# A change to a kernel

A Trainium2 kernel in raw Bass. Each change is traced through the code before it is run; then its result is given, and at the end why.

## The inputs

From the reference program:

~~~python
kernel_name = 'mk_hybrid_d1_jaxref_r8_90fca9'
~~~

The reference program's inputs, by name, type and shape:

~~~text
L0_attn_a_x: float32 [4, 1024, 128]
L0_attn_a_omega_proj_w: float32 [2016, 128]
L0_attn_a_omega_proj_b: float32 [2016]
L0_attn_a_omega_out_w: float32 [128, 64]
L0_attn_a_omega_out_b: float32 [128]
L0_attn_a_vq_proj_in_w: float32 [64, 128]
L0_attn_a_vq_proj_in_b: float32 [64]
L0_attn_a_vq_proj_out_w: float32 [128, 64]
L0_attn_a_vq_proj_out_b: float32 [128]
L0_attn_a_codebook: float32 [32, 64]
L0_attn_a_omega_mix: float32 []
L0_attn_a_vq_mix: float32 []
L0_attn_a_norm_w: float32 [128]
L0_attn_b_Wq: float32 [16, 8, 128]
L0_attn_b_bq: float32 [16, 8]
L0_attn_b_Wk: float32 [16, 8, 128]
L0_attn_b_bk: float32 [16, 8]
L0_attn_b_Wv: float32 [16, 8, 128]
L0_attn_b_bv: float32 [16, 8]
L0_attn_b_Wo: float32 [128, 128]
L0_attn_b_bo: float32 [128]
L0_ffn_router_w: float32 [8, 128]
L0_ffn_w1: float32 [8, 128, 256]
L0_ffn_w2: float32 [8, 256, 128]
~~~

## The kernel

This version passes the check below. Parts that the changes do not touch are left out, as marked.

~~~python
from contextlib import ExitStack
import concourse.bass as bass
from concourse import mybir
ALU = mybir.AluOpType
ACT = mybir.ActivationFunctionType
AX = mybir.AxisListType
F32 = mybir.dt.float32
F32R = mybir.dt.float32r
I32 = mybir.dt.int32
U32 = mybir.dt.uint32
P = 128
B, L, D = 4, 1024, 128
TPB = L // P
BLK = 512
NBLK = B * L // BLK
TPK = BLK // P
LNA = 4
RMA = 2
OD = 64
VD, VC = 64, 32
E, HID = 8, 256
CH = HID // P
H, DH = 16, 8
HG = 4
NG = H // HG
RB = 32
STEPS = 2 * TPB
BSTEPS = NG * STEPS
LN_EPS, RMS_EPS, NORM_EPS = 1e-5, 1e-6, 1e-12
RSQRT_MAGIC = 1597463007.0
OMEGA_HALF = OD * OD // 2
C_ID, C_NMQ, C_NMK, C_IOTA, C_ONE, C_END = 0, 128, 129, 130, 162, 163
def ds(start, n):
    return bass.ds(start, n)
class Chain:
    def __init__(self, eng, sem):
        self.eng, self.sem, self.n, self.base = eng, sem, 0, 0
    def __call__(self, ins):
        self.n += 1
        ins.then_inc(self.sem, 1)
        self.eng.wait_ge(self.sem, self.base + self.n)
    def enter(self, rounds_done, per_round):
        self.base, self.n0 = rounds_done * per_round, self.n
    def leave(self, rounds, per_round):
        assert self.n - self.n0 == per_round, (self.n - self.n0, per_round)
        self.base, self.n = 0, self.n0 + rounds * per_round
FFN_CHAIN = 23
ATT_CHAIN = 44
def hybrid_layer(nc, a, out):
    ctx = ExitStack()
    with ctx:
        def sb(name, shape, dt=F32):
            return ctx.enter_context(nc.sbuf_tensor(name, shape, dt))
        def ps(name, shape, dt=F32):
            return ctx.enter_context(nc.psum_tensor(name, shape, dt))
        def sem(name):
            return ctx.enter_context(nc.semaphore(name))
# ... lines 58 to 64 left out
        Q = sb("Q", [P, NG, L], F32R)
        PB = sb("PB", [P, 2, HG, BLK])
        SC = sb("SC", [P, 4096])
        VH = sb("VH", [P, 2048])
# ... lines 69 to 84 left out
        small = sb("small", [P, 64])
        ones = sb("ones", [P, P])
        wexp = sb("wexp", [P, TPK * E])
        hb = sb("hb", [P, TPK, D])
# ... lines 89 to 92 left out
        relu_b, sq_b = PB[:, 0], PB[:, 1]
        hTa = PB[:].rearrange("p a j n -> p (a j n)")
        w_om = SC[:]
        ob = SC[:, 0:1024].rearrange("p (t c) -> p t c", c=P)
        oT2 = SC[:, 1024:2048]
        MX = SC[:, 2048:2560].rearrange("p (t c) -> p t c", c=P)
        accS = SC[:, 2560:3072]
        qf = SC[:, 3072:4096].rearrange("p (u n) -> p u n", u=2)
        tA = SC[:, 0:1024].rearrange("p (u n) -> p u n", u=2)
        sqA = SC[:, 1024:1536]
        w2f = w2s[:].rearrange("p k d -> p (k d)")
        hbA = w2f.rearrange("p (r t d) -> p r t d", r=LNA, d=D)
# ... lines 105 to 134 left out
        Wouth = vgf[0:OD, 1408:1536]
        Mg = SC[:, 1536:2048].rearrange("p (b d) -> p b d", b=B)
        wpi = vgf[:, 1536:1600]
        wpo = vgf[0:VD, 1600:1728]
        code = vgf[0:VC, 1728:1792]
        coden = vgf[0:VC, 1792:1856]
        bpb = vgf[0:B, 1856:1920]
        crow = SC[:, 2048:2560].rearrange("p (b d) -> p b d", b=B)
        row = lgT[0:1, :].rearrange("p (k d) -> p k d", k=4)
        cbrow = vgf[0:1, 1920:2048]
# ... lines 145 to 154 left out
        sc4 = sb("sc4", [B, VC])
        m84 = sb("m84", [B, 8])
        ix4 = sb("ix4", [B, 8], U32)
        if4 = sb("if4", [B, 1])
        oh = sb("oh", [B, VC])
        ohT = sb("ohT", [VC, B])
        pad = sb("pad", [1, 1])
        bvc = sb("bvc", [P, 1])
        mix = small[:, 0:1]
        vqm = small[:, 1:2]
        six = ps("six", [P, 6, BLK])
        big, s1 = six[:, 0:4], six[:, 4:6]
        se = six[:, 0:2]
        sl = six[:, 0:HG]
        sm = six[:, 2:6].rearrange("p (r a) n -> p r (a n)", a=2)
        acc = ps("acc", [P, BLK])
        misc = ps("misc", [P, BLK])
        S = {n: sem(n) for n in (
            "x0_loaded", "x1_loaded", "x2_loaded", "x3_loaded", "cst_loaded", "w1_loaded", "w2_loaded",
            "wom_loaded", "vq_loaded", "attw_loaded", "wqk_loaded", "ub_loaded", "bu0_loaded", "bu1_loaded",
            "dve_step", "h_ready", "lnt_done", "ht_ready", "hlo_ready",
            "w1_split", "rw_split", "wqk_split", "km_zeroed", "pool_zeroed", "fills_done",
            "hm_ready", "vqp_done", "par_done", "par_taken", "ubt_done", "nn_ready", "om_done", "om_taken",
            "cn_ready", "cnt_done", "cnt_taken", "vsc_done", "oh_ready", "oht_done", "oht_taken", "code_done",
            "vq_ready", "crow_done", "crow_ready", "mg_ready", "cb_ready", "cbr_done", "cbr_taken", "cbb_done",
            "cbb_ready", "a2_done", "a2_sq", "t_ready", "x1_ready",
            "router_done", "lgt_stored", "lg_done", "lg_taken", "d_ready", "ed_ready",
            "hid_done", "relu_done", "sqv_done", "sqa_done", "y_done", "comb_done",
            "s2_done", "s1_done", "pv_done", "exp_done", "max_done", "acc_stored",
            "qkp_done", "qkp_taken", "qk_split", "km_stored", "mx_ready", "mxt_done", "q_shifted",
            "ot_done", "o_normed", "obt_done", "obt_stored", "wo_done", "x_added", "x_biased",
            "v_done", "v_stored", "vg_ready", "out_stored", "mx_zeroed")}
        G_ = S.__getitem__
        x_loaded = [G_(f"x{b}_loaded") for b in range(B)]
        block = ctx.enter_context(nc.Block())
        def ln_count(kind, n):
            return NBLK * kind + n + 1
        def bank_a1(n):
            return misc[:] if n % 2 == 0 else acc[:]
        @block.sync
        def _(sp):
            xv = a["x"].rearrange("b (p i) d -> p b (i d)", p=P)
            for b in range(B):
                sp.dma_start(x[:, b * L:(b + 1) * L], xv[:, b, :]).then_inc(x_loaded[b], 16)
                if b == 0:
                    sp.dma_start(cst[:], a["cst"]).then_inc(G_("cst_loaded"), 16)
            sp.dma_start(w1f.rearrange("p (e h) -> p e h", e=E),
                         a["w1"].rearrange("e d h -> d e h")).then_inc(G_("w1_loaded"), 16)
            sp.dma_start(w_om, a["w_om"]).then_inc(G_("wom_loaded"), 16)
            for dst, src in ((Wout, a["woutT"]), (wpi, a["wpiT"]), (wpo, a["wpoT"]), (code, a["cb"]),
                             (row[0:1, 0, :], a["bpo"]), (row[0:1, 1, :], a["bout"]), (row[0:1, 2, :], a["bo"]),
                             (bpc[:], a["bpi"].rearrange("a n -> n a")), (bpb, a["bpi"].broadcast_to([B, VD])),
                             (mix, a["mix"].broadcast_to([P, 1])), (vqm, a["vqm"].broadcast_to([P, 1])),
                             (nwb[:], a["nw"].broadcast_to([P, D])), (bvc[:], a["bv"].rearrange("a n -> n a"))):
                sp.dma_start(dst, src).then_inc(G_("vq_loaded"), 16)
            for dst, src in ((wqf[:, 0:NG * P], a["wqs"]), (wqf[:, NG * P:2 * NG * P], a["wks"]),
                             (rwf[:], a["rwT"])):
                sp.dma_start(dst, src).then_inc(G_("wqk_loaded"), 16)
            for dst, src in ((wvT[:], a["wvT"]), (woT[:], a["woT"]), (bqk[:, 0:NG], a["bqs"]),
                             (bqk[:, NG:2 * NG], a["bks"])):
                sp.dma_start(dst, src).then_inc(G_("attw_loaded"), 16)
            for hv in range(2):
                if hv == 0:
                    sp.wait_ge(G_("w1_split"), 2)
                else:
                    sp.wait_ge(G_("lnt_done"), NBLK)
                sp.dma_start(par_buf[hv][32:32 + B, :], a["b_om"][:, hv * OMEGA_HALF:(hv + 1) * OMEGA_HALF]
                             .broadcast_to([B, OMEGA_HALF])).then_inc(G_(f"bu{hv}_loaded"), 16)
            for hv in range(2):
                sp.wait_ge(G_("par_taken"), 4 * (hv + 1))
                for b in range(B):
                    sp.dma_start(Ub[hv * 32:(hv + 1) * 32, b, :],
                                 par_buf[hv][b:b + 1, :].rearrange("o (i j) -> o i j", j=OD)
                                 ).then_inc(G_("ub_loaded"), 16)
            sp.wait_ge(G_("ub_loaded"), 32 * B)
            sp.dma_start(w2s[:], a["w2"].rearrange("e (c h) d -> h (e c) d", c=CH)).then_inc(G_("w2_loaded"), 16)
            def spread_keys(done, g):
                for half in range(2):
                    sp.wait_ge(G_("qk_split"), 4 * done + 2 * half + 1)
                    for j in range(HG):
                        sp.dma_start(Km[RB * j:RB * (j + 1), g, j, half * BLK:(half + 1) * BLK].bitcast(F32),
                                     Kst[RB * j:RB * (j + 1), :].bitcast(F32)).then_inc(G_("km_stored"), 16)
            sp.wait_ge(G_("km_zeroed"), 1)
            spread_keys(0, 0)
            spread_keys(1, 1)
            with sp.Fori(0, B - 1) as b:
                for g in range(NG):
                    spread_keys(4 * b + g + 2, (g + 2) % NG)
            spread_keys(4 * (B - 1) + 2, 2)
            spread_keys(4 * (B - 1) + 3, 3)
            ov = out.rearrange("b (p u i) d -> p b u (i d)", p=P, u=2)
            with sp.Fori(0, B) as b:
                for u in range(2):
                    sp.wait_ge(G_("comb_done"), E * (NBLK + 2 * b + u + 1))
                    sp.dma_start(ov[:, ds(b, 1), u, :], x[:, ds(b * L + u * BLK, BLK)]
                                 .rearrange("p (o n) -> p o n", o=1)).then_inc(G_("out_stored"), 16)
            sp.wait_ge(G_("out_stored"), 16 * NBLK)
        @block.gpsimd
        def _(pl):
            pl.memset(ones[:], 1.0).then_inc(G_("fills_done"), 1)
            pl.wait_ge(G_("cst_loaded"), 16)
            pl.wait_ge(G_("w1_loaded"), 16)
            pl.tensor_copy(w1h[:], w1f).then_inc(G_("w1_split"), 1)
            pl.wait_ge(G_("w1_split"), 1)
            pl.tensor_tensor(w1l[:], w1f, w1h[:].bitcast(F32), ALU.subtract).then_inc(G_("w1_split"), 1)
            pl.wait_ge(G_("wqk_loaded"), 48)
            pl.tensor_copy(rwh[:], rwf[:]).then_inc(G_("rw_split"), 1)
            pl.wait_ge(G_("rw_split"), 1)
            pl.tensor_tensor(rwl[:], rwf[:], rwh[:].bitcast(F32), ALU.subtract).then_inc(G_("rw_split"), 1)
            for g in range(NG):
                ins = pl.memset(Km[:, g].bitcast(F32), 0.0)
            ins.then_inc(G_("km_zeroed"), 1)
            def residual_add(n):
                pl.wait_ge(G_("t_ready"), n + 1)
                pl.tensor_tensor(x[:, n * BLK:(n + 1) * BLK], x[:, n * BLK:(n + 1) * BLK], tA[:, n % 2, :],
                                 ALU.add).then_inc(G_("x1_ready"), 1)
            def low_part(kind, n):
                m = NBLK * (kind - 1) + n + 1
                pl.wait_ge(G_("ht_ready"), ln_count(kind, n))
                pl.tensor_tensor(hTl[:, ds((n % 4) * BLK, BLK)], hf_block(n), hTh[:, ds((n % 4) * BLK, BLK)]
                                 .bitcast(F32), ALU.subtract).then_inc(G_("hlo_ready"), 1)
                return m
            def hf_block(n):
                return VH[:, ds(1024 + (n % 2) * BLK, BLK)]
            for n in range(NBLK):
                residual_add(n)
                if n == NBLK - RMA - 1:
                    low_part(1, 0)
            low_part(1, 1)
            wq4 = wqf.rearrange("p (a g c) -> p a g c", a=2, g=NG)
            for s, (hi, lo) in enumerate(((wqh, wql), (wkh, wkl))):
                pl.tensor_copy(hi[:], wq4[:, s]).then_inc(G_("wqk_split"), 1)
                pl.wait_ge(G_("wqk_split"), 2 * s + 1)
                pl.tensor_tensor(lo[:], wq4[:, s], hi[:].bitcast(F32), ALU.subtract).then_inc(G_("wqk_split"), 1)
            pl.wait_ge(G_("wqk_split"), 4)
            pl.memset(Vg[:], 0.0).then_inc(G_("pool_zeroed"), 1)
            pl.memset(MX, 0.0).then_inc(G_("mx_zeroed"), 1)
            pl.wait_ge(G_("pool_zeroed"), 1)
            pl.memset(Vg[:, :, :, :, DH:DH + 1], 1.0).then_inc(G_("pool_zeroed"), 1)
            with pl.Fori(2, NBLK) as n:
                low_part(1, n)
            def bias_block(n):
                pl.wait_ge(G_("h_ready"), ln_count(2, n))
                xb = x[:, ds(n * BLK, BLK)].rearrange("p (t c) -> p t c", c=D)
                pl.tensor_tensor(xb, xb, cbb[:].rearrange("p (o c) -> p o c", o=1).broadcast_to([P, TPK, D]),
                                 ALU.add).then_inc(G_("x_biased"), 1)
            def group_values(g):
                v = Vst.rearrange("p (t h d) -> p t h d", t=TPB, d=DH)[:, :, HG * g:HG * (g + 1), :]
                pl.tensor_tensor(Vg[:, g % 2, :, :, 0:DH], v, one.broadcast_to([P, TPB, HG, DH]), ALU.mult).then_inc(G_("vg_ready"), 1)
            low_part(2, 0)
            low_part(2, 1)
            pl.wait_ge(G_("v_stored"), 2)
            pl.wait_ge(G_("pool_zeroed"), 2)
            group_values(0)
            pl.wait_ge(G_("cbb_ready"), 1)
            bias_block(0)
            bias_block(1)
            def attention_batch(b, last):
                group_values(1)
                if not last:
                    for u in range(2):
                        low_part(2, 2 * b + 2 + u)
                        bias_block(2 * b + 2 + u)
                for g in (2, 3):
                    pl.wait_ge(G_("pv_done"), BSTEPS * b + STEPS * (g - 1))
                    group_values(g)
                if not last:
                    pl.wait_ge(G_("v_stored"), 2 * b + 4)
                    pl.wait_ge(G_("pv_done"), BSTEPS * b + STEPS * 3)
                    group_values(0)
                if not last:
                    pl.wait_ge(G_("pv_done"), BSTEPS * b + BSTEPS)
            with pl.Fori(0, B - 1) as b:
                attention_batch(b, False)
            attention_batch(B - 1, True)
            low_part(3, 0)
            with pl.Fori(1, NBLK) as n:
                low_part(3, n)
        @block.scalar
        def _(act):
            def ht_out(kind, n, guard=None):
                act.wait_ge(G_("lnt_done"), ln_count(kind, n))
                if guard is not None:
                    act.wait_ge(*guard)
                act.activation(VH[:, ds(1024 + (n % 2) * BLK, BLK)], misc[:], ACT.Copy)
                act.activation(hTh[:, ds((n % 4) * BLK, BLK)], misc[:], ACT.Copy).then_inc(G_("ht_ready"), 1)
            for n in range(NBLK):
                act.wait_ge(G_("lnt_done"), ln_count(0, n))
                act.activation(hTa[:, n * BLK:(n + 1) * BLK], bank_a1(n), ACT.Copy,
                               accum_out=hsum[:, n:n + 1]).then_inc(G_("ht_ready"), 1)
            for n in range(NBLK):
                act.wait_ge(G_("a2_done"), n + 1)
                if n:
                    act.wait_ge(G_("a2_sq"), n)
                for i in range(TPK):
                    ins = act.activation(sqA[:, i * D:(i + 1) * D], big[:, n % 4, i * P:(i + 1) * P], ACT.Square,
                                         accum_out=ssq[:, n * TPK + i:n * TPK + i + 1])
                ins.then_inc(G_("a2_sq"), 1)
                if n == NBLK - RMA - 1:
                    act.wait_ge(G_("ub_loaded"), 32 * B)
                    ht_out(1, 0)
            def lo_free(kind, n):
                return G_("hlo_ready"), NBLK * (kind - 1) + n - 1
            def experts_block(f, n, last, beside=None):
                N = NBLK * f + n
                act.wait_ge(G_("router_done"), N + 1)
                act.activation(lgT[:], s1[0:E, 0, :], ACT.Copy).then_inc(G_("lgt_stored"), 1)
                for e in range(E):
                    for c in range(CH):
                        q = CH * e + c
                        act.wait_ge(G_("hid_done"), CH * E * N + q + 1)
                        if c == 0 and not (f == 0 and n_is(n, 0) and e < 2):
                            act.wait_ge(G_("sqv_done"), E * N + e - 1)
                        act.activation(relu_b[:, q % 4, :], big[:, q % 2, :], ACT.Relu
                                       ).then_inc(G_("relu_done"), 1)
                    act.wait_ge(G_("relu_done"), CH * E * N + CH * e + 2)
                    if not (f == 0 and n_is(n, 0) and e < 2):
                        act.wait_ge(G_("y_done"), E * N + e - 1)
                    act.activation(sq_b[:, 2 * (e % 2) + 1, :], relu_b[:, (CH * e + 1) % 4, :], ACT.Square
                                   ).then_inc(G_("sqa_done"), 1)
                    if e == 1:
                        act.wait_ge(G_("d_ready"), N + 1)
                        act.activation(ed[:], dd[:], ACT.Exp).then_inc(G_("ed_ready"), 1)
                    if e == 6 and not last:
                        ht_out(2 * f + 1, n + 1, lo_free(2 * f + 1, n + 1))
                    if beside:
                        beside(e)
            def n_is(n, v):
                return isinstance(n, int) and n == v
            def experts(f):
                experts_block(f, 0, False, attention_end if f else None)
                with act.Fori(1, NBLK - 1) as n:
                    experts_block(f, n, False)
                experts_block(f, NBLK - 1, True, None if f else attention_start)
            def attention_start(e):
                if e == 0:
                    act.wait_ge(G_("attw_loaded"), 64)
                    act.activation(bqs, bqk[:, 0:NG], ACT.Copy, scale=DH ** -0.5).then_inc(G_("cb_ready"), 1)
                    act.wait_ge(G_("cb_ready"), 1)
                elif e in (1, 5):
                    ht_out(2, e // 5)
                elif e in (3, 4, 7):
                    proj_out(0, {3: 0, 4: 1, 7: 2}[e], 0)
            def attention_end(e):
                if e in (2, 3):
                    output_rows(B - 1, e - 2)
            def proj_out(count, task, g):
                act.wait_ge(G_("qkp_done"), count + task + 1)
                if not (isinstance(count, int) and count + task < 1):
                    act.wait_ge(G_("qk_split"), count + task)
                bias = bqs[:, g:g + 1] if task % 2 else bqk[:, NG + g:NG + g + 1]
                scale = DH ** -0.5 if task % 2 else 1.0
                act.activation(qf[:, task % 2, :], misc[:], ACT.Identity, bias=bias, scale=scale)
                act.activation(tr[:], misc[:], ACT.Identity, bias=bias, scale=scale
                               ).then_inc(G_("qkp_taken"), 1)
            def v_out(count, r):
                act.wait_ge(G_("v_done"), count + r + 1)
                act.activation(Vst[:, r * BLK:(r + 1) * BLK], misc[:], ACT.Copy).then_inc(G_("v_stored"), 1)
# ... lines 413 to 419 left out
            def output_rows(b, r):
                act.wait_ge(G_("obt_done"), 2 * b + r + 1)
                act.activation(oT2[:, r * BLK:(r + 1) * BLK], misc[:], ACT.Copy).then_inc(G_("obt_stored"), 1)
            def attention_batch(b, first, last):
                for k in range(BSTEPS):
                    g, kk = divmod(k, STEPS)
                    for j in range(HG):
                        act.wait_ge(G_("s2_done"), HG * (BSTEPS * b + k) + j + 1)
                        if j == 0 and not (first and k < 2):
                            act.wait_ge(G_("pv_done"), BSTEPS * b + k - 1)
                        scores = sl[:, j, :] if last and g == NG - 1 else se[:, j % 2, :]
                        act.activation(PB[:, k % 2, j, :], scores, ACT.Exp).then_inc(G_("exp_done"), 1)
                    if kk in (0, 8) and k > 0:
# ... lines 433 to 443 left out
                    if not last and g in (0, 1) and kk == 14:
                        ht_out(2, 2 * b + 2 + g, (G_("hlo_ready"), NBLK + 2 * b + 1 + g))
                    if last and g == 3 and kk == 9:
                        ht_out(3, 0, (G_("v_done"), 2 * B))
            def acc_out(b, i, first=False):
                act.wait_ge(G_("pv_done"), BSTEPS * b + 8 * (i + 1))
                if not (first and i == 0):
                    act.wait_ge(G_("ot_done"), 8 * b + i)
                act.activation(accS, acc[:], ACT.Copy).then_inc(G_("acc_stored"), 1)
            attention_batch(0, True, False)
            with act.Fori(1, B - 1) as b:
# ... lines 455 to 459 left out
        def _(dve):
            link = Chain(dve, G_("dve_step"))
            def rsqrt(v, y, t):
                yi = y.bitcast(I32)
                link(dve.tensor_scalar(yi, v.bitcast(I32), 1, None, ALU.arith_shift_right))
                link(dve.tensor_scalar(yi, yi, -1.0, RSQRT_MAGIC, ALU.mult, ALU.add))
                for _ in range(3):
                    link(dve.tensor_tensor(t, y, y, ALU.mult))
                    link(dve.scalar_tensor_tensor(out=t, in0=t, scalar=-0.5, in1=v, op0=ALU.mult, op1=ALU.mult))
                    link(dve.scalar_tensor_tensor(out=y, in0=t, scalar=1.5, in1=y, op0=ALU.add, op1=ALU.mult))
            def ln_stats(n, tiles=TPK):
                for i in range(tiles):
                    ins = dve.bn_stats(st[:, i, :], x[:, ds(n * BLK + i * D, D)])
                link(ins)
                dve.memset(pad[:], 0.0)
                for i in range(tiles):
                    ins = dve.bn_aggr(mv[:, i, :], st[:, i, :])
                link(ins)
                link(dve.tensor_scalar(ve[:, 0:tiles], mv[:, 0:tiles, 1], LN_EPS, None, ALU.add))
            def ln_rsqrt(tiles=TPK):
                rsqrt(ve[:, 0:tiles], rs[:, 0:tiles], nt[:, 0:tiles])
            def ln_apply(n, dst, k):
                for i in range(TPK):
                    c = k * TPK + i
                    ins = dve.tensor_scalar(dst[:, i, :], x[:, ds(n * BLK + i * D, D)], mv[:, c, 0:1],
                                            rs[:, c:c + 1], ALU.subtract, ALU.mult)
                ins.then_inc(G_("h_ready"), 1)
            def ln_norm(kind, n):
                if not (kind == 1 and n_is(n, 0)):
                    dve.wait_ge(G_("lnt_done"), ln_count(kind, n) - 1)
                ln_apply(n, hb, 0)
            def layer_norm(kind, n):
                ln_stats(n)
                ln_rsqrt()
                ln_norm(kind, n)
            def n_is(n, v):
                return isinstance(n, int) and n == v
            def over_b(ap):
                return ap.broadcast_to([ap.shape[0], B, D])
            for n in range(0, NBLK, LNA):
                for b in range(n // 2, (n + LNA) // 2):
# ... lines 501 to 524 left out
            def omega_params(c):
                dve.wait_ge(G_(f"bu{c // 4}_loaded"), 16)
                dve.wait_ge(G_("par_done"), c + 1)
                buf, cols = par_buf[c // 4], slice((c % 4) * BLK, (c % 4 + 1) * BLK)
                dve.tensor_tensor(buf[0:B, cols], big[0:B, c % 4, :], buf[32:32 + B, cols], ALU.add
                                  ).then_inc(G_("par_taken"), 1)
            dve.wait_ge(G_("vqp_done"), 1)
# ... lines 532 to 545 left out
            omega_params(5)
            dve.wait_ge(G_("vsc_done"), 1)
            link(dve.tensor_copy(sc4[:], s1[0:B, 1, 64:64 + VC]))
            link(dve.max(m84[:], sc4[:]))
            link(dve.max_index(ix4[:], m84[:], sc4[:]))
            link(dve.tensor_copy(if4[:], ix4[:, 0:1]))
            dve.tensor_scalar(oh[:], iota[0:B, :], if4[:, 0:1], None, ALU.is_equal).then_inc(G_("oh_ready"), 1)
            omega_params(6)
            omega_params(7)
            dve.wait_ge(G_("oht_done"), 1)
            dve.tensor_copy(ohT[:], s1[0:VC, 1, 128:128 + B]).then_inc(G_("oht_taken"), 1)
            dve.wait_ge(G_("code_done"), 1)
            link(dve.tensor_tensor(vqT[:], s1[0:VD, 1, 160:160 + B], vT[:], ALU.subtract))
            dve.tensor_tensor(vqT[:], vqT[:], vT[:], ALU.add).then_inc(G_("vq_ready"), 1)
            link(dve.memset(crow, 0.0))
            dve.wait_ge(G_("crow_done"), 1)
            link(dve.tensor_tensor(crow[0:1], s1[0:1, 0, :].rearrange("p (b d) -> p b d", b=B),
                                   over_b(row[0:1, 0:1, :]), ALU.add))
            dve.scalar_tensor_tensor(out=crow[0:1], in0=crow[0:1], scalar=vqm[0:1, :], in1=over_b(row[0:1, 3:4, :]),
                                     op0=ALU.mult, op1=ALU.add).then_inc(G_("crow_ready"), 1)
            idb = ident.rearrange("p (o d) -> p o d", o=1)
            dve.tensor_copy(Mg[OD:P], over_b(idb[OD:P]))
            dve.wait_ge(G_("ubt_done"), 1)
            dve.tensor_tensor(Nn[:], misc[0:OD, 0:B * OD].rearrange("p (b j) -> p b j", b=B), Ub,
                              ALU.subtract).then_inc(G_("nn_ready"), 1)
            for s in range(3):
                dve.wait_ge(G_("om_done"), s + 1)
                z = acc[0:OD, :].rearrange("p (b d) -> p b d", b=B)
                y = Mg[0:OD]
                if s == 0:
                    dve.scalar_tensor_tensor(out=y, in0=z, scalar=1.0 / 6.0, in1=over_b(Wouth.rearrange(
                        "p (o d) -> p o d", o=1)), op0=ALU.mult, op1=ALU.add).then_inc(G_("om_taken"), 1)
                elif s == 1:
                    dve.tensor_tensor(y, z, over_b(Wout.rearrange("p (o d) -> p o d", o=1)), ALU.add
                                      ).then_inc(G_("om_taken"), 1)
                else:
                    link(dve.tensor_tensor(y, z, over_b(Wout.rearrange("p (o d) -> p o d", o=1)), ALU.add))
            dve.scalar_tensor_tensor(out=Mg[0:OD], in0=Mg[0:OD], scalar=mix[0:OD, :], in1=over_b(idb[0:OD]),
                                     op0=ALU.mult, op1=ALU.add).then_inc(G_("mg_ready"), 1)
            for n in range(0, NBLK, RMA):
                if n == NBLK - 2 * RMA:
                    dve.wait_ge(G_("x1_ready"), 1)
                    layer_norm(1, 0)
                tiles = RMA * TPK
                dve.wait_ge(G_("a2_sq"), n + RMA)
                link(dve.tensor_scalar(ve[:, 0:tiles], ssq[:, n * TPK:n * TPK + tiles], 1.0 / D, RMS_EPS,
                                       ALU.mult, ALU.add))
                ln_rsqrt(tiles)
                for k in range(RMA):
                    if n + k >= 2:
                        dve.wait_ge(G_("x1_ready"), n + k - 1)
                    for i in range(TPK):
                        c = k * TPK + i
                        ins = dve.scalar_tensor_tensor(out=tA[:, k, i * D:(i + 1) * D],
                                                       in0=big[:, (n + k) % 4, i * D:(i + 1) * D],
                                                       scalar=rs[:, c:c + 1], in1=nwb[:], op0=ALU.mult, op1=ALU.mult)
                    ins.then_inc(G_("t_ready"), 1)
            def add_expert(f, n, e):
                N = NBLK * f + n
                dve.wait_ge(G_("y_done"), E * N + e + 1)
                if not (f == 0 and n_is(n, 0) and e == 0):
                    dve.wait_ge(G_("comb_done"), E * N + e)
                for i in range(TPK):
                    xt = x[:, ds(n * BLK + i * D, D)]
                    ins = dve.scalar_tensor_tensor(out=xt, in0=big[:, 2 + e % 2, i * D:(i + 1) * D],
                                                   scalar=wexp[:, i * E + e:i * E + e + 1], in1=xt,
                                                   op0=ALU.mult, op1=ALU.add)
                ins.then_inc(G_("comb_done"), 1)
            def top_two(N):
                dve.wait_ge(G_("lg_done"), N + 1)
                dve.tensor_copy(lg[:], s1[:, 1, 0:TPK * E].rearrange("p (t e) -> p t e", e=E)
                                ).then_inc(G_("lg_taken"), 1)
                dve.wait_ge(G_("lg_taken"), N + 1)
                dve.memset(pad[:], 0.0)
                for i in range(TPK):
                    ins = dve.max(m8[:, i, :], lg[:, i, :])
                link(ins)
                dve.tensor_tensor(dd[:], m8[:, :, 1], m8[:, :, 0], ALU.subtract).then_inc(G_("d_ready"), 1)
                for i in range(TPK):
                    ins = dve.max_index(ix[:, i, :], m8[:, i, :], lg[:, i, :])
                link(ins)
                link(dve.tensor_copy(ixf[:], ix[:, :, 0:2]))
            def expert_weights(N):
                dve.wait_ge(G_("ed_ready"), N + 1)
                link(dve.tensor_scalar(eds[:], ed[:], 1.0, None, ALU.add))
                link(dve.reciprocal(pr[:, 0, :], eds[:]))
                link(dve.tensor_tensor(pr[:, 1, :], ed[:], pr[:, 0, :], ALU.mult))
                io = iota[:, 0:E].rearrange("p (o e) -> p o e", o=1).broadcast_to([P, TPK, E])
                for s, w in enumerate((wa, wb)):
                    ins = dve.tensor_tensor(w[:], io, ixf[:, :, s:s + 1].broadcast_to([P, TPK, E]), ALU.is_equal)
                link(ins)
                for s, w in enumerate((wa, wb)):
                    ins = dve.tensor_tensor(w[:], w[:], pr[:, s, :].rearrange("p (t o) -> p t o", o=1)
                                            .broadcast_to([P, TPK, E]), ALU.mult)
# ... lines 640 to 642 left out
            def experts_block(f, n, last, beside=None):
                N = NBLK * f + n
                for e in range(E):
                    dve.wait_ge(G_("relu_done"), CH * E * N + CH * e + 1)
                    if not (f == 0 and n_is(n, 0) and e < 2):
                        dve.wait_ge(G_("y_done"), E * N + e - 1)
                    rl = relu_b[:, (CH * e) % 4, :]
                    dve.tensor_tensor(sq_b[:, 2 * (e % 2), :], rl, rl, ALU.mult).then_inc(G_("sqv_done"), 1)
                    if e == 0 and not n_is(n, 0):
                        add_expert(f, n - 1, E - 1)
                    if e == 1:
                        top_two(N)
                        expert_weights(N)
                    if e == 2:
                        add_expert(f, n, 0)
                    if e >= 2:
                        add_expert(f, n, e - 1)
                    if not last and e == 3:
                        if f == 0:
                            dve.wait_ge(G_("x1_ready"), NBLK)
                        ln_stats(n + 1)
                    if not last and e == 4:
                        ln_rsqrt()
                    if not last and e == 5:
                        ln_norm(2 * f + 1, n + 1)
                    if beside:
                        beside(e)
            def experts(f):
                experts_block(f, 0, False, attention_end if f else None)
                with dve.Fori(1, NBLK - 1) as n:
                    link.enter(n - 1, FFN_CHAIN)
                    experts_block(f, n, False)
                    link.leave(NBLK - 2, FFN_CHAIN)
                experts_block(f, NBLK - 1, True, None if f else attention_start)
                add_expert(f, NBLK - 1, E - 1)
            def attention_start(e):
# ... lines 679 to 690 left out
            def attention_end(e):
                if e == 0:
                    normalise(B - 1, 7)
                elif e in (3, 4):
                    add_output(B - 1, e - 3)
            def split_out(count, task, g):
                dve.wait_ge(G_("qkp_taken"), count + task + 1)
                u = task // 2
                if task % 2:
                    dst, mask = Q[:, g, u * BLK:(u + 1) * BLK], nmq
                else:
                    dst, mask = Kst[:], nmk
                    if not (isinstance(count, int) and count + task == 0):
                        dve.wait_ge(G_("km_stored"), count * 32 + u * 64)
                dve.scalar_tensor_tensor(out=dst, in0=tr[:].bitcast(F32), scalar=mask, in1=qf[:, task % 2, :],
                                         op0=ALU.mult, op1=ALU.add).then_inc(G_("qk_split"), 1)
            def maxima(count, kk):
                for i in range(2):
                    t, j = kk // 2, 2 * (kk % 2) + i
                    dve.wait_ge(G_("s1_done"), count + 2 * kk + i + 1)
                    dve.reduce_max(mxp[:, t, j:j + 1], sm[:, i, :], AX.X).then_inc(G_("max_done"), 1)
            def minus_max(count, half):
                dve.wait_ge(G_("max_done"), count + STEPS * (half + 1))
                mh = MX.rearrange("p t (j r) -> p t j r", r=RB)
                mq = mxp[:, TPK * half:TPK * (half + 1)]
                link(dve.tensor_scalar(mh[:, :, :, 24].bitcast(F32R), mq, -1.0, None, ALU.mult))
                dve.scalar_tensor_tensor(out=mh[:, :, :, 25], in0=mq, scalar=-1.0, in1=mh[:, :, :, 24],
                                         op0=ALU.mult, op1=ALU.subtract).then_inc(G_("mx_ready"), 1)
            def shift_queries(count, g, half):
                dve.wait_ge(G_("mxt_done"), count + half + 1)
                qh = Q[:, g, half * BLK:(half + 1) * BLK]
                dve.tensor_tensor(qh, misc[:], qh.bitcast(F32), ALU.add).then_inc(G_("q_shifted"), 1)
            def normalise(b, i):
                g, u = i // 2, i % 2
                dve.wait_ge(G_("ot_done"), 8 * b + i + 1)
                o4 = misc[:].rearrange("p (t j r) -> p t j r", t=TPK, r=RB)
                link(dve.reciprocal(rc[:], o4[:, :, :, DH]))
                dst = ob[:, TPK * u:TPK * (u + 1), HG * DH * g:HG * DH * (g + 1)]
                dve.tensor_tensor(dst.rearrange("p t (j d) -> p t j d", d=DH), o4[:, :, :, 0:DH],
                                  rc[:].rearrange("p t (j o) -> p t j o", o=1).broadcast_to([P, TPK, HG, DH]),
                                  ALU.mult).then_inc(G_("o_normed"), 1)
# ... lines 732 to 743 left out
            def add_output(b, r):
                dve.wait_ge(G_("wo_done"), 2 * b + r + 1)
                dve.wait_ge(G_("x_biased"), 2 * b + r + 1)
                xb = x[:, ds(b * L + r * BLK, BLK)]
                dve.tensor_tensor(xb, misc[:], xb, ALU.add).then_inc(G_("x_added"), 1)
# ... lines 749 to 791 left out
        def _(pe):
            def ln_transpose(kind, n):
                pe.wait_ge(G_("h_ready"), ln_count(kind, n))
                for i in range(TPK):
                    ins = pe.transpose(misc[:, i * P:(i + 1) * P], hb[:, i, :], ident)
                ins.then_inc(G_("lnt_done"), 1)
            pe.wait_ge(G_("cst_loaded"), 16)
            for n in range(NBLK):
# ... lines 800 to 805 left out
                if n == LNA - 1:
# ... lines 807 to 811 left out
                    pe.wait_ge(G_("fills_done"), 1)
                    pe.matmul(s1[:, 0, 0:D], ones[0:1, :], cbrow, start=True, stop=True).then_inc(G_("cbb_done"), 1)
            pe.wait_ge(G_("hm_ready"), 1)
            pe.matmul(s1[0:VD, 0, 0:B], wpi, hm[:], start=True, stop=True)
            pe.matmul(s1[0:B, 0, 64:128], hm[:], wpi, start=True, stop=True).then_inc(G_("vqp_done"), 1)
            pe.wait_ge(G_("wom_loaded"), 16)
            def omega_params(c):
                if c >= 4:
                    pe.wait_ge(G_("par_taken"), c - 3)
                pe.matmul(big[0:B, c % 4, :], hm[:], w_om[:, c * BLK:(c + 1) * BLK], start=True, stop=True
                          ).then_inc(G_("par_done"), 1)
            for c in range(4):
                omega_params(c)
            pe.wait_ge(G_("cn_ready"), 1)
            pe.transpose(s1[0:VD, 1, 0:VC], coden, ident[0:VC, 0:VC])
            pe.transpose(s1[0:VD, 1, VC:VC + B], v4n[:], ident[0:B, 0:B]).then_inc(G_("cnt_done"), 1)
            omega_params(4)
            omega_params(5)
            pe.wait_ge(G_("cnt_taken"), 1)
            pe.matmul(s1[0:B, 1, 64:64 + VC], vnT[:], cnT[:], start=True, stop=True).then_inc(G_("vsc_done"), 1)
            omega_params(6)
            omega_params(7)
            pe.wait_ge(G_("oh_ready"), 1)
            pe.transpose(s1[0:VC, 1, 128:128 + B], oh[:], ident[0:B, 0:B]).then_inc(G_("oht_done"), 1)
            pe.wait_ge(G_("oht_taken"), 1)
            pe.matmul(s1[0:VD, 1, 160:160 + B], code, ohT[:], start=True, stop=True).then_inc(G_("code_done"), 1)
            pe.wait_ge(G_("vq_ready"), 1)
            for b in range(B):
                ins = pe.matmul(s1[0:1, 0, b * D:(b + 1) * D], vqT[:, b:b + 1], wpo, start=True, stop=True)
            ins.then_inc(G_("crow_done"), 1)
            pe.wait_ge(G_("ub_loaded"), 32 * B)
            pe.wait_ge(G_("ht_ready"), NBLK)
            for b in range(B):
                ins = pe.transpose(misc[0:OD, b * OD:(b + 1) * OD], Ub[:, b, :], ident[0:OD, 0:OD])
            ins.then_inc(G_("ubt_done"), 1)
            pe.wait_ge(G_("nn_ready"), 1)
            for s in range(3):
                if s:
                    pe.wait_ge(G_("om_taken"), s)
                for b in range(B):
                    ins = pe.matmul(acc[0:OD, b * D:(b + 1) * D], Nn[:, b, :], Wout if s == 0 else Mg[0:OD, b, :],
                                    start=True, stop=True)
                ins.then_inc(G_("om_done"), 1)
            pe.wait_ge(G_("crow_ready"), 1)
            pe.wait_ge(G_("mg_ready"), 1)
            for n in range(NBLK):
                if n >= 4:
                    pe.wait_ge(G_("t_ready"), n - 3)
                for i in range(TPK):
                    T = n * TPK + i
                    pe.matmul(big[:, n % 4, i * D:(i + 1) * D], hTa[:, T * P:(T + 1) * P], Mg[:, n // 2, :],
                              start=True, stop=False)
                    ins = pe.matmul(big[:, n % 4, i * D:(i + 1) * D], ones[:], crow[:, n // 2, :],
                                    start=False, stop=True)
                ins.then_inc(G_("a2_done"), 1)
                if n == NBLK - RMA - 1:
                    ln_transpose(1, 0)
            def n_is(n, v):
                return isinstance(n, int) and n == v
            def three(dst, wh, wl, hoff, width=BLK):
                hh, hl = hTh[:, ds(hoff, width)], hTl[:, ds(hoff, width)]
                pe.matmul(dst, wh, hh, start=True, stop=False)
                pe.matmul(dst, wl, hh, start=False, stop=False)
                return pe.matmul(dst, wh, hl, start=False, stop=True)
            def expert_out(N, e):
                pe.wait_ge(G_("sqv_done"), E * N + e + 1)
                pe.wait_ge(G_("sqa_done"), E * N + e + 1)
                if not (n_is(N, 0) and e < 2):
                    pe.wait_ge(G_("comb_done"), E * N + e - 1)
                for i in range(TPK):
                    for c in range(CH):
                        ins = pe.matmul(big[:, 2 + e % 2, i * D:(i + 1) * D],
                                        sq_b[:, 2 * (e % 2) + c, i * P:(i + 1) * P], w2s[:, CH * e + c, :],
                                        start=(c == 0), stop=(c == CH - 1))
                ins.then_inc(G_("y_done"), 1)
            def experts_block(f, n, last, beside=None):
                N = NBLK * f + n
                hoff = (n % 4) * BLK
                pe.wait_ge(G_("hlo_ready"), 2 * NBLK * f + n + 1)
                three(s1[0:E, 0, :], rwh[:], rwl[:], hoff).then_inc(G_("router_done"), 1)
                for e in range(E):
                    if e == 1:
                        pe.wait_ge(G_("lgt_stored"), N + 1)
                        if not n_is(N, 0):
                            pe.wait_ge(G_("lg_taken"), N)
                    for c in range(CH):
                        q = CH * e + c
                        if not (n_is(N, 0) and q < 2):
                            pe.wait_ge(G_("relu_done"), CH * E * N + q - 1)
                        w = slice(q * P, (q + 1) * P)
                        three(big[:, q % 2, :], w1h[:, w], w1l[:, w], hoff).then_inc(G_("hid_done"), 1)
                    if e == 0 and not n_is(n, 0):
                        expert_out(N - 1, E - 1)
                    if e == 1:
                        for i in range(TPK):
                            ins = pe.transpose(s1[:, 1, i * E:(i + 1) * E], lgT[:, i * P:(i + 1) * P],
                                               ident[0:E, 0:E])
                        ins.then_inc(G_("lg_done"), 1)
                    if e > 0:
                        expert_out(N, e - 1)
                    if e == 6 and not last:
                        pe.wait_ge(G_("ht_ready"), ln_count(2 * f + 1, n))
                        ln_transpose(2 * f + 1, n + 1)
                    if beside:
                        beside(e)
            def experts(f):
                if f == 0:
                    pe.wait_ge(G_("rw_split"), 2)
                    pe.wait_ge(G_("w1_split"), 2)
                    pe.wait_ge(G_("w2_loaded"), 16)
                experts_block(f, 0, False, attention_end if f else None)
                with pe.Fori(1, NBLK - 1) as n:
                    experts_block(f, n, False)
                experts_block(f, NBLK - 1, True, None if f else attention_start)
                expert_out(NBLK * f + NBLK - 1, E - 1)
            def attention_start(e):
                if e == 0:
                    pe.wait_ge(G_("wqk_split"), 4)
                    ln_transpose(2, 0)
                elif e == 2:
                    pe.wait_ge(G_("hlo_ready"), NBLK + 1)
# ... lines 933 to 936 left out
                elif e == 4:
                    pe.wait_ge(G_("qkp_taken"), 2)
                    ln_transpose(2, 1)
                elif e == 6:
                    pe.wait_ge(G_("hlo_ready"), NBLK + 2)
# ... lines 942 to 961 left out
            def project(count, task, g, b):
                wh, wl = ((wkh, wkl), (wqh, wql))[task % 2]
                three(misc[:], wh[:, g, :], wl[:, g, :], (b % 2) * 2 * BLK + (task // 2) * BLK
                      ).then_inc(G_("qkp_done"), 1)
            def values(r):
                for i in range(TPK):
                    ins = pe.matmul(misc[:, i * P:(i + 1) * P], hf[:, r, i * P:(i + 1) * P], wvT[:],
                                    start=True, stop=True)
                ins.then_inc(G_("v_done"), 1)
            def first_pass(count, g, kk, i):
                t, j = kk // 2, 2 * (kk % 2) + i
                if not (isinstance(count, int) and count == 0 and kk == 0):
                    pe.wait_ge(G_("max_done"), count + 2 * kk + i - 1)
                for th in range(2):
                    ins = pe.matmul(sm[:, i, th * BLK:(th + 1) * BLK], Q[:, g, t * P:(t + 1) * P],
                                    Km[:, g, j, th * BLK:(th + 1) * BLK], start=True, stop=True)
                ins.then_inc(G_("s1_done"), 1)
            def turn_maxima(count, half):
                pe.wait_ge(G_("mx_ready"), count + half + 1)
                for i in range(TPK):
                    ins = pe.transpose(misc[:, i * P:(i + 1) * P], MX[:, i, :], ident)
                ins.then_inc(G_("mxt_done"), 1)
            def turn_output(b, i):
                pe.wait_ge(G_("acc_stored"), 8 * b + i + 1)
                for t in range(TPK):
                    ins = pe.transpose(misc[:, t * P:(t + 1) * P], accS[:, t * P:(t + 1) * P], ident)
                ins.then_inc(G_("ot_done"), 1)
            def group_ready(done, g):
                pe.wait_ge(G_("qk_split"), 4 * done + 4)
                pe.wait_ge(G_("km_stored"), 128 * done + 128)
# ... lines 992 to 1012 left out
            def output_transpose(b, r):
                for t in range(TPK):
                    ins = pe.transpose(misc[:, t * P:(t + 1) * P], ob[:, TPK * r + t, :], ident)
                ins.then_inc(G_("obt_done"), 1)
            def output_times_wo(b, r):
                if r == 0:
                    pe.wait_ge(G_("obt_stored"), 2 * b + 2)
                for t in range(TPK):
                    c = (TPK * r + t) * P
                    ins = pe.matmul(misc[:, t * P:(t + 1) * P], oT2[:, c:c + P], woT[:], start=True, stop=True)
                ins.then_inc(G_("wo_done"), 1)
            def attention_batch(b, first, last):
                prev = None if first else (G_("o_normed"), 8 * b - 1)
                for k in range(BSTEPS):
                    g, kk = divmod(k, STEPS)
# ... lines 1028 to 1030 left out
                    def second_pass(j):
                        banks = 2 if more else HG
                        if not (first and k == 0 and j < 2):
                            free = banks if kk or j > 1 else 2
                            pe.wait_ge(G_("exp_done"), HG * (BSTEPS * b + k) + j - free + 1)
                        pe.matmul(sl[:, j % banks, :], Km[:, g, j, t * P:(t + 1) * P],
                                  Q[:, g, u * BLK:(u + 1) * BLK], start=True, stop=True
                                  ).then_inc(G_("s2_done"), 1)
                    if kk == 0:
                        pe.wait_ge(G_("q_shifted"), 2 * Gn + 1)
                        if more:
                            group_ready(Gn + 1, (g + 1) % NG)
                        else:
                            pe.wait_ge(G_("max_done"), 2 * STEPS * NG * B)
                    if kk == 8:
# ... lines 1046 to 1076 left out
                    if last and g == 3 and kk == 8:
                        task = (ln_transpose, (3, 0), "ht_ready", ln_count(3, 0))
                    if kk == 14 and g < 2 and not last:
                        task = (ln_transpose, (2, 2 * b + 2 + g), "ht_ready", ln_count(2, 2 * b + 2 + g))
                    if kk == 12:
                        task = (turn_output, (b, 2 * g), "o_normed", 8 * b + 2 * g + 1)
# ... lines 1083 to 1090 left out
            def times_values(b, k, first=False):
                g, kk = divmod(k, STEPS)
                t = kk % TPB
                pe.wait_ge(G_("exp_done"), HG * (BSTEPS * b + k + 1))
                if kk == 0:
                    pe.wait_ge(G_("vg_ready"), 4 * b + g + 1)
                if t == 0 and not (first and k == 0):
                    pe.wait_ge(G_("acc_stored"), 8 * b + k // 8)
                for j in range(HG):
                    ins = pe.matmul(acc[RB * j:RB * (j + 1), :], Vg[:, g % 2, t, j, :], PB[:, k % 2, j, :],
                                    start=(t == 0), stop=(t == TPB - 1))
                ins.then_inc(G_("pv_done"), 1)
# ... lines 1103 to 1109 left out
def kernel(**inputs):
# ... lines 1111 to 1120 left out
    def stacked(w):
        o = np.zeros((D, NG, HG, RB), np.float32)
        t = w.reshape(NG, HG, DH, D).transpose(3, 0, 1, 2)
        for k in range(3):
            o[:, :, :, k * DH:(k + 1) * DH] = t
        return o.reshape(D, NG * P)
    def stacked_bias(v, one):
        o = np.zeros((NG, HG, RB), np.float32)
        for k in range(3):
            o[:, :, k * DH:(k + 1) * DH] = v.reshape(NG, HG, DH)
        o[:, :, 3 * DH:3 * DH + 2] = one
        return o.reshape(NG, P).T
    cst = np.zeros((P, C_END), np.float32)
    cst[:, :P] = np.eye(P)
# ... lines 1135 to 1154 left out
    for name, v in arrays.items():
        v = np.ascontiguousarray(v)
        feeds[f"in_{name}"] = v
        aps[name] = nc.dram_tensor(f"in_{name}", v.shape, mybir.dt.from_np(v.dtype), kind="ExternalInput").ap()
    res = nc.dram_tensor("out_0", (B, L, D), F32, kind="ExternalOutput").ap()
    hybrid_layer(nc, aps, res)
    done = run_bass_kernel_spmd(nc, [feeds], core_ids=[0])
    return done.results[0]["out_0"]
~~~

## The check

Each version is built for the chip and then run in the instruction-level simulator with its race detector on. The run must end, and the outputs must be finite and agree with the reference within bounds. A version can fail by a data race, a semaphore race, a deadlock, NaN or inf, wrong values, a read of memory that it has not written, or a refusal by the build. The simulator fills memory that was never written with NaN and refuses most reads of bytes that still belong to an earlier tile. The race detector takes semaphore waits and drains, with what follows from them, as order. Queue order serves between TensorE's matmuls and transposes, except in the row-tile case below; on another engine it does not order a compute instruction's write after an earlier compute instruction's read, whatever the distance. It also counts as data races, when nothing orders them, two engines on one PSUM bank and 32-partition quadrant, reads included; two matmuls from different row tiles of one tiling mode into one bank and quadrant; and two Pool instructions in which different Q7 cores both read or both write the same 16 partitions, the cores being counted from each operand's start partition. A wait on an engine's compute instruction covers its earlier compute instructions. Most reads of SBUF or PSUM bytes last written under another tensor's name are refused, padding included.

## Change 1, to the kernel above

~~~diff
--- before.py
+++ after.py
@@ -15,7 +15,7 @@
 NBLK = B * L // BLK
 TPK = BLK // P
 LNA = 4
-RMA = 2
+RMS_GROUPS = ((0, 2), (2, 2), (4, 4))
 OD = 64
 VD, VC = 64, 32
 E, HID = 8, 256
@@ -191,6 +191,8 @@
             return NBLK * kind + n + 1
         def bank_a1(n):
             return misc[:] if n % 2 == 0 else acc[:]
+        def bank_a2(n):
+            return six[:, n, :] if n < 6 else acc[:] if n == 6 else six[:, 3, :]
         @block.sync
         def _(sp):
             xv = a["x"].rearrange("b (p i) d -> p b (i d)", p=P)
@@ -278,7 +280,7 @@
                 return VH[:, ds(1024 + (n % 2) * BLK, BLK)]
             for n in range(NBLK):
                 residual_add(n)
-                if n == NBLK - RMA - 1:
+                if n == RMS_GROUPS[-1][0] - 1:
                     low_part(1, 0)
             low_part(1, 1)
             wq4 = wqf.rearrange("p (a g c) -> p a g c", a=2, g=NG)
@@ -347,12 +349,11 @@
                 if n:
                     act.wait_ge(G_("a2_sq"), n)
                 for i in range(TPK):
-                    ins = act.activation(sqA[:, i * D:(i + 1) * D], big[:, n % 4, i * P:(i + 1) * P], ACT.Square,
+                    ins = act.activation(sqA[:, i * D:(i + 1) * D], bank_a2(n)[:, i * P:(i + 1) * P], ACT.Square,
                                          accum_out=ssq[:, n * TPK + i:n * TPK + i + 1])
                 ins.then_inc(G_("a2_sq"), 1)
-                if n == NBLK - RMA - 1:
-                    act.wait_ge(G_("ub_loaded"), 32 * B)
-                    ht_out(1, 0)
+            act.wait_ge(G_("ub_loaded"), 32 * B)
+            ht_out(1, 0)
             def lo_free(kind, n):
                 return G_("hlo_ready"), NBLK * (kind - 1) + n - 1
             def experts_block(f, n, last, beside=None):
@@ -582,22 +583,22 @@
                     link(dve.tensor_tensor(y, z, over_b(Wout.rearrange("p (o d) -> p o d", o=1)), ALU.add))
             dve.scalar_tensor_tensor(out=Mg[0:OD], in0=Mg[0:OD], scalar=mix[0:OD, :], in1=over_b(idb[0:OD]),
                                      op0=ALU.mult, op1=ALU.add).then_inc(G_("mg_ready"), 1)
-            for n in range(0, NBLK, RMA):
-                if n == NBLK - 2 * RMA:
+            for n, blocks in RMS_GROUPS:
+                if n == RMS_GROUPS[-1][0]:
                     dve.wait_ge(G_("x1_ready"), 1)
                     layer_norm(1, 0)
-                tiles = RMA * TPK
-                dve.wait_ge(G_("a2_sq"), n + RMA)
+                tiles = blocks * TPK
+                dve.wait_ge(G_("a2_sq"), n + blocks)
                 link(dve.tensor_scalar(ve[:, 0:tiles], ssq[:, n * TPK:n * TPK + tiles], 1.0 / D, RMS_EPS,
                                        ALU.mult, ALU.add))
                 ln_rsqrt(tiles)
-                for k in range(RMA):
+                for k in range(blocks):
                     if n + k >= 2:
                         dve.wait_ge(G_("x1_ready"), n + k - 1)
                     for i in range(TPK):
                         c = k * TPK + i
-                        ins = dve.scalar_tensor_tensor(out=tA[:, k, i * D:(i + 1) * D],
-                                                       in0=big[:, (n + k) % 4, i * D:(i + 1) * D],
+                        ins = dve.scalar_tensor_tensor(out=tA[:, k % 2, i * D:(i + 1) * D],
+                                                       in0=bank_a2(n + k)[:, i * D:(i + 1) * D],
                                                        scalar=rs[:, c:c + 1], in1=nwb[:], op0=ALU.mult, op1=ALU.mult)
                     ins.then_inc(G_("t_ready"), 1)
             def add_expert(f, n, e):
@@ -855,17 +856,17 @@
             pe.wait_ge(G_("crow_ready"), 1)
             pe.wait_ge(G_("mg_ready"), 1)
             for n in range(NBLK):
-                if n >= 4:
-                    pe.wait_ge(G_("t_ready"), n - 3)
+                if n == NBLK - 1:
+                    pe.wait_ge(G_("t_ready"), 4)
                 for i in range(TPK):
                     T = n * TPK + i
-                    pe.matmul(big[:, n % 4, i * D:(i + 1) * D], hTa[:, T * P:(T + 1) * P], Mg[:, n // 2, :],
+                    pe.matmul(bank_a2(n)[:, i * D:(i + 1) * D], hTa[:, T * P:(T + 1) * P], Mg[:, n // 2, :],
                               start=True, stop=False)
-                    ins = pe.matmul(big[:, n % 4, i * D:(i + 1) * D], ones[:], crow[:, n // 2, :],
+                    ins = pe.matmul(bank_a2(n)[:, i * D:(i + 1) * D], ones[:], crow[:, n // 2, :],
                                     start=False, stop=True)
                 ins.then_inc(G_("a2_done"), 1)
-                if n == NBLK - RMA - 1:
-                    ln_transpose(1, 0)
+            ln_transpose(1, 0)
+            pe.wait_ge(G_("t_ready"), 6)
             def n_is(n, v):
                 return isinstance(n, int) and n == v
             def three(dst, wh, wl, hoff, width=BLK):
~~~

### Trace

1. Hunks in order.
- `RMA` becomes `RMS_GROUPS = ((0, 2), (2, 2), (4, 4))`.
- New `bank_a2(n)`: blocks 0 to 5 use `six` banks 0 to 5, block 6 uses `acc`, block 7 uses `six[:, 3]`.
- Pool: `low_part(1, 0)` moves from after `residual_add(5)` to after `residual_add(3)`. It waits on `ht_ready`.
- ACT: the squares read `bank_a2(n)`. The `ub_loaded` wait and `ht_out(1, 0)` move from n == 5 to after the loop.
- DVE: groups of 2, 2 and 4 blocks. `layer_norm(1, 0)` moves from n == 4 (`NBLK - 2 * RMA`) to n == 4 (`RMS_GROUPS[-1][0]`), the same place. `tiles` reaches 16, and the destination is `tA[:, k % 2]`.
- PE: a `t_ready >= 4` wait only at n == 7. The matmuls write `bank_a2(n)`. `ln_transpose(1, 0)` moves after the loop, followed by `t_ready >= 6`.

2. Constants. NBLK = 4·1024/512 = 8 and TPK = 4. `ln_count(1, 0)` = 8 + 0 + 1 = 9. The kind-0 loop gives 8 increments of `ht_ready`, so value 9 comes from `ht_out(1, 0)`.

3. Can the A2 phase deadlock? The order on each engine is as follows.
- Pool: `residual_add(0..3)` waits `t_ready >= 1..4`. Then `low_part(1, 0)` waits `ht_ready >= 9`. Then `residual_add(4..7)`.
- ACT: square n waits `a2_done >= n + 1`. After square 7, `ht_out(1, 0)` waits `lnt_done >= 9`.
- PE: blocks 0 to 6 have no `t_ready` wait. Block 7 waits `t_ready >= 4`. Then `ln_transpose(1, 0)` waits `h_ready >= 9`.
- DVE group (0, 2): waits `a2_sq >= 2` and takes `t_ready` to 1 and 2.
- DVE group (2, 2): waits `a2_sq >= 4`. Block 2 waits `x1_ready >= 1` and block 3 waits `x1_ready >= 2`. Pool supplies both, and `t_ready` reaches 4.
- PE can then run block 7, so `a2_done` = 8 and `a2_sq` = 8.
- DVE group (4, 4): waits `x1_ready >= 1`, then runs `layer_norm(1, 0)`. It skips the `lnt_done` wait and raises `h_ready` to 9 before the wait `a2_sq >= 8`.
- PE then transposes (`lnt_done` = 9), ACT copies (`ht_ready` = 9), and Pool runs `low_part(1, 0)`.
- DVE block 4 needs `x1_ready >= 3` and block 5 needs `>= 4`. Both come before `low_part`. Block 6 needs `>= 5`, from `residual_add(4)`, which follows `low_part` and `t_ready >= 5`.

None of the waits before DVE blocks 6 and 7 depends on these two blocks, so the phase completes.

4. Earlier users of the new banks. Bank 4 (`s1[:, 0]`) was last read by DVE in the `crow` add after `crow_done`. Bank 5 was read by DVE for `vqT`, `ohT` and `sc4`. PE waits `crow_ready >= 1` and `mg_ready >= 1` before the loop. Both increments sit on later DVE instructions, which cover the earlier reads. DVE's reads of `acc` (`z`, s = 2) precede `mg_ready`. ACT's `bank_a1` reads of `acc` are covered by PE's `ht_ready >= NBLK`. The reader of `s1[:, 0, 0:D]` after `cbb_done` is in lines left out. Printed PE writes to that bank already follow it, so no new order is needed.

5. Block 7 reuses bank 3. `t_ready >= 4` is the increment on DVE's last read of block 3. That group waited `a2_sq >= 4`, so ACT's read of bank 3 is covered too. For ACT and DVE on one bank, DVE reads a block only after `a2_sq >= n + blocks`, and ACT's later reads are of other banks. ACT's read of block 7 in bank 3 follows `a2_done >= 8`, hence `t_ready >= 4`.

6. Later writers of banks 3, 4, 5 and `acc`.
- The router `three(s1[0:E, 0, :], ...)` writes bank 4 after PE's `t_ready >= 6`, which covers blocks 4 and 5 in banks 4 and 5.
- The hidden matmuls use banks 0 and 1, last read at blocks 0 and 1.
- `expert_out(0, 0)` writes bank 2, last read at block 2.
- `expert_out(0, 1)` writes bank 3. It skips `comb_done` but waits `sqv_done >= 2`, a DVE instruction queued after the whole RMS loop, so block 7's read is covered.
- `acc` is next written in attention, behind many such DVE waits.

These writers are all ordered.

7. `tA` slots. `k % 2` equals `(n + k) % 2` because every group start is even, which matches Pool's `tA[:, n % 2]`. Block 6 writes slot 0 after `x1_ready >= 5` (Pool's read of block 4). Block 7 writes slot 1 after `x1_ready >= 6`. The reuse is ordered.

8. Widths. The last group uses `ve[:, 0:16]`, `rs[:, 0:16]`, `nt[:, 0:16]` and `ssq[:, 16:32]`, with c up to 15. The allocations are left out. LNA = 4 with `mv[:, c]` and `c = k * TPK + i` in `ln_apply` implies 16 tiles in the first norm, so a width of 16 is consistent with the printed code. The `rs` write after `ln_apply` follows the linked `tensor_scalar`, whose wait covers earlier DVE reads. The group-(2, 2) writes follow the same link.

9. The moved `ht_out(1, 0)` writes `VH[:, 1024:1536]` and `hTh[:, 0:512]`, and it reads `misc`. It now runs later, still behind `ub_loaded` and `lnt_done >= 9`. The PE write to `misc` follows `nn_ready`, which covers DVE's read. `hb` is written by `ln_apply` at the same place as before. ACT reads `misc` while DVE reads `six` and `acc`, which are different banks.

10. The moved `low_part(1, 0)` lets the experts start earlier. PE's `experts_block` waits `hlo_ready >= 1`, which now arrives before `residual_add(4)`. Does expert work then overwrite something still in use?
- ACT's Relu writes `relu_b`, part of `PB`, which is `hTa`. PE's A2 matmuls read `hTa`, but `hid_done` comes from later PE matmuls and covers them.
- DVE's `add_expert` and `sq_b` writes come after the RMS loop in DVE's queue.
- `add_expert(0, 0, 0)` writes x block 0, which Pool wrote before the `x1_ready >= 1` wait.
- `ln_stats(n + 1)` keeps its `x1_ready >= NBLK` wait.
- Pool's `low_part(1, 1)` still follows `residual_add(7)`.
- `hTl[:, 0:512]` may alias a `par_buf`. Its write follows `ht_ready >= 9`, hence `ub_loaded`, as before.

No printed overlap is left unordered.

11. Semaphore counts. The increments per semaphore are unchanged in number and source, and each printed one here has a single producer. The `dve_step` chain loses one group of links, counted at build time by `Chain.n`. `FFN_CHAIN` concerns only the expert loop. PE's wait `t_ready >= 6` is reachable by step 3.

12. Accumulation. Each i pair in a bank is `start=True` then `start=False` on the same columns, closed before the next pair starts. `acc[:]` and `six[:, n, :]` are both [128, 512] fp32, one bank each. Block 6 writes all 512 columns of `acc` before ACT and DVE read it.

13. Weighing. No cycle, race or wrong index was found in the printed lines. The riskiest new access is block 7 rewriting bank 3, closed by `pe.wait_ge(G_("t_ready"), 4)`. Next is the router write to bank 4, closed by `pe.wait_ge(G_("t_ready"), 6)`. The remaining doubt lies in the unprinted widths of `ve`, `rs` and `nt`, and in unprinted aliases. The version is expected to pass.

Verdict before the run: it passes the check (chance of passing: 85 in 100).

### Result

The version passed the check.

## Why change 1 passed

A near version failed with a data race:

~~~text
PsumBankConflict: PSUM bank conflict (core 0): PE WRITE(six) and the earlier DVE READ(six) both use PSUM bank 5, partitions 0-31, and nothing orders them: the earlier instruction is DVE instruction #261 and engine PE is only synchronized with DVE instructions through #257.
[cut]
~~~

From that version to this one:

~~~diff
--- before.py
+++ after.py
@@ -867,5 +867,5 @@
                 ins.then_inc(G_("a2_done"), 1)
             ln_transpose(1, 0)
-            pe.wait_ge(G_("t_ready"), 5)
+            pe.wait_ge(G_("t_ready"), 6)
             def n_is(n, v):
                 return isinstance(n, int) and n == v
~~~

The change spreads the eight blocks over `six` banks 0 to 5, `acc`, and bank 3 again, so blocks 4 and 5 now sit in `s1` = `six[:, 4:6]`, which the expert phase writes next. DVE raises `t_ready` once per block, so the count after its last read of block 5, in bank 5, is 6. The line `pe.wait_ge(G_("t_ready"), 6)` after `ln_transpose(1, 0)` puts every later PE write behind that read.

The near version waited for 5, which covers the reads up to block 4 in bank 4 but not block 5 in bank 5. The message reports a PE write to bank 5, partitions 0-31, with PE synchronized through DVE #257 while the read is #261, four instructions later, one block of TPK = 4 reads. The write is likely `pe.transpose(s1[:, 1, i * E:(i + 1) * E], lgT[...], ...)` at `e == 1`. Its waits `lgt_stored` and `relu_done` come from ACT, `lg_taken` is skipped for N = 0, and `expert_out(N, 0)` with its `sqv_done` wait is issued after it.

The rule comes from the message and the check: two engines on one bank and quadrant need a semaphore order. The Trainium skill, "PSUM — Partial Sum Buffer", states that such an overlap raises an error and corrupts reads on trn2; a chip was not run. The original kernel read only banks 0 to 3 in this loop.

The trace in hindsight. Step 6 decided it: `t_ready >= 6` "covers blocks 4 and 5 in banks 4 and 5". It named only the router's write to bank 4, which needs 5, and never listed the `lgT` transposes into `s1[:, 1, ...]`, the likely writer that makes 6 necessary; step 13 repeats the omission.

Step 6's list of writers is incomplete.

Steps 4, 8 and 10 rested on left-out lines. The pass settles, for the simulator, the widths of `ve`, `rs`, `nt` and the aliases.

To carry over. When a change moves PSUM results into banks that a later phase also writes, list every later writer of each bank and recount the wait value against the increment that follows the last read of that bank.
